# A change to a kernel

A Trainium2 kernel in raw Bass. Each change is traced through the code before it is run; then its result is given, and at the end why.

## The inputs

From the reference program:

~~~python
kernel_name = 'mk_perceiver_d1_seqx_r4_199f71'
~~~

The reference program's inputs, by name, type and shape:

~~~text
x: float32 [32, 64, 512]
ctx_2048: float32 [32, 256, 512]
mask_BxS2_bk0: bool [32, 256]
L0_attn_wq_a_w: float32 [384, 512]
L0_attn_wq_a_b: float32 [384]
L0_attn_q_norm_w: float32 [384]
L0_attn_wq_b_w: float32 [3072, 384]
L0_attn_wq_b_b: float32 [3072]
L0_attn_wkv_a_w: float32 [192, 512]
L0_attn_wkv_a_b: float32 [192]
L0_attn_kv_norm_w: float32 [128]
L0_attn_wkv_b_w: float32 [4096, 128]
L0_attn_wo_w: float32 [512, 2048]
L0_attn_wo_b: float32 [512]
L0_ffn_gate_w: float32 [512, 8]
L0_ffn_up_w: float32 [512, 2048]
L0_ffn_down_w: float32 [2048, 512]
L0_ffn_expert_weight: float32 [512, 512]
L0_ffn_ln_gamma: float32 [512]
L0_ffn_ln_beta: float32 [512]
~~~

## The kernel

This version passes the check below. Parts that the changes do not touch are left out, as marked.

~~~python
from contextlib import ExitStack
import concourse.bass as bass
from concourse import mybir
F32 = mybir.dt.float32
F32R = mybir.dt.float32r
BF16 = mybir.dt.bfloat16
U8 = mybir.dt.uint8
U16 = mybir.dt.uint16
ALU = mybir.AluOpType
ACT = mybir.ActivationFunctionType
AX_X = mybir.AxisListType.X
P = 128
BATCH, SEQ, HID, CTX = 32, 64, 512, 256
TOK = BATCH * SEQ
PAIRS = TOK // P
KH = HID // P
HEADS, QLR, KVLR, NOPE, ROPE, VD = 16, 384, 128, 128, 64, 128
KQ = QLR // P
QKD = NOPE + ROPE
ZW = QLR + KVLR + ROPE
QUADS, BLK = 4, 32
ZBLK = KQ + 2
ZB = QUADS * ZBLK * BLK
HP = HEADS // 2
VECTORS = HEADS + KQ
INTER, NEXP = 2048, 8
# ... lines 27 to 46 left out
class Area:
    def __init__(self, nc, stage, at, end):
        self.nc, self.stage, self.at, self.end = nc, stage, at, end
    def __call__(self, name, shape, dt=F32):
        t = self.nc.alloc_sbuf_tensor_at(self.stage + "_" + name, shape, dt, offset=self.at)
        self.at += room(shape, dt)
        assert self.at <= self.end, (name, self.at, self.end)
        return t
    def pair(self, name, shape):
        return self(name + "_hi", shape, F32R), self(name + "_lo", shape, F32R)
WQ_COLS = HEADS * QKD
RAW_A, RAW_B = 2 * HEADS * P + KQ * WQ_COLS + 6 * HID, 10 * HID
OVER_X = 10
class Memory:
    def __init__(self, nc):
        def at(name, shape, offset, dt=F32):
            return nc.alloc_sbuf_tensor_at("m_" + name, shape, dt, offset=offset)
        low = -(-nc.sbuf_base // 64) * 64
        base, top = low + 7168, 229344
        self.low = Area(nc, "m", low, base)
        end = top - 1792
        kept = Area(nc, "m", end, top)
        self.vec_rows, self.vec_cols = kept("vec_rows", [VECTORS + HP, P]), kept("vec_cols", [P, VECTORS])
        self.ident = kept("ident", [P, P])
        self.causal = kept("causal", [P, HEADS // 4 * 32])
        self.q_bias, self.rope_bias = kept("q_bias", [P, HEADS]), kept("rope_bias", [P, HP])
        self.neg_half, self.eps = kept("neg_half", [P, 4]), kept("eps", [P, 4])
        self.bias_cols = at("bias_cols", [P, HEADS, 35], low)
        self.bias_rows = at("bias_rows", [P, P], low + room([P, HEADS, 35]))
        tile = room([P, HID])
        half = room([P, HEADS * P])
        wq, wvo = room([P, KQ, WQ_COLS]), room([P, HEADS, HID])
        self.raw = at("raw", [P, RAW_A + RAW_B], base)
        self.keys_raw = self.raw[:, 0:HEADS * P].rearrange("p (h c) -> p h c", h=HEADS)
        self.values_raw = self.raw[:, HEADS * P:2 * HEADS * P].rearrange("p (h c) -> p h c", h=HEADS)
        self.wq_raw = self.raw[:, 2 * HEADS * P:2 * HEADS * P + KQ * WQ_COLS].rearrange("p (k n) -> p k n", k=KQ)
        self.out_raw = self.raw[:, 2 * HEADS * P + KQ * WQ_COLS:].rearrange("p (h n) -> p h n", h=HEADS)
        unit = [P, 6 * HEADS // 4 * 32]
        self.sc, self.pT_hi = at("sc", unit, base), at("pT_hi", unit, base, F32R)
        self.pT, self.pT_lo = at("pT", unit, base + room(unit)), at("pT_lo", unit, base + room(unit), F32R)
        self.by_sin1 = at("by_sin1", [P, 4 * P], base + 2 * room(unit))
        assert 2 * room(unit) + room([P, 4 * P]) <= half
        self.oT_hi = at("oT_hi", [P, HEADS // 4, 4 * P], base + half, F32R)
        self.wq_lo = at("wq_lo", [P, KQ, WQ_COLS], base + 2 * half, F32R)
        self.wvo_lo = at("wvo_lo", [P, HEADS, HID], base + 2 * half + wq, F32R)
        tail = base + 2 * half + wq + wvo
        self.x_tiles = tail - OVER_X * tile
        ctx = tail + (PAIRS - OVER_X) * tile
        self.loads = Area(nc, "m", tail, ctx)
        self.contexts = Area(nc, "x", ctx, ctx + 8 * KH * tile)
        self.rest = Area(nc, "x", ctx + 8 * KH * tile, end)
        self.wq_hi = at("wq_hi", [P, KQ, WQ_COLS], ctx, F32R)
        self.wvo_hi = at("wvo_hi", [P, HEADS, HID], ctx + wq, F32R)
        a = ctx + wq + wvo
        self.after = (a, end)
        def over(name, shape, offset, dt=F32):
            return nc.alloc_sbuf_tensor_at("f_" + name, shape, dt, offset=offset)
        def weight(name, shape, hi, lo):
            return (over(name + "_hi", shape, hi, F32R), over(name + "_raw", shape, lo), over(name + "_lo", shape, lo, F32R))
        self.up = weight("up", [P, KH, INTER], ctx, base + 2 * half)
        self.down = weight("down", [P, KI, HID], ctx + wq, base + 2 * half + wq)
        up = room([P, KH, INTER])
        quad, part, z_in = 4 * tile, KH // 2 * room([P, 4 * P]), room([P, 4, ZW + ROPE])
        self.x2 = over("x2", [P, 4, HID], tail)
        self.x_in = over("x_in", [P, 4 * QUADS, KH, BLK], a)
        self.xn = over("xn", [P, HID], tail + z_in)
        ex = room([P, KH, NEXP + HID])
        ex_at = a + quad
        self.ex = weight("ex", [P, KH, NEXP + HID], ex_at, ex_at + ex)
        self.h = over("h", [P, 2, 512], low)
        start, slots = ex_at + 2 * ex, 6 * tile
        self.hT = ([over(f"hT_hi{n}", [P, 4 * P], start + n * tile, F32R) for n in range(6)],
                   [over(f"hT_lo{n}", [P, 4 * P], base + n * tile, F32R) for n in range(6)])
        self.y = [over("y0", [P, HID], tail + quad), over("y1", [P, HID], base + slots),
                  over("y2", [P, HID], low + 2 * tile), over("y3", [P, HID], base + slots + tile)]
        self.gamma = over("gamma", [P, HID], start + slots)
        self.beta = over("beta", [P, HID], start + slots + tile)
        xnT_hi = over("xnT_hi", [P, KH, 4 * P], start + slots + 2 * tile, F32R)
        assert start + slots + 2 * tile + quad <= end
        self.row = over("row", [P, HID], start + slots + 2 * tile + quad)
# ... lines 127 to 135 stand in the diff
        self.top, self.scale = free("top", [P, 4, 8]), free("scale", [P, 4])
class Banks:
    def __init__(self, nc, ctx):
        (self.turn0, self.free, self.score, self.prob, self.turn1, self.read, self.z0, self.z1) = (
            ctx.enter_context(nc.psum_tensor("b_" + n, [P, 512], F32))
            for n in "turn0 free score prob turn1 read z0 z1".split())
        self.ring = [self.turn0, self.free, self.score, self.prob]
def stage_x(nc, ctx, A, scratch, mem, banks, w):
    sb, pair = mem.rest, mem.rest.pair
    x_all = nc.alloc_sbuf_tensor_at("x_x_all", [P, PAIRS, HID], F32, offset=mem.x_tiles)
    RING = 4
    ctxT = mem.contexts("ctxT", [P, RING, KH, 2 * CTX])
    ctx_in = mem.contexts("ctx_in", [P, RING, KH, HID])
    ident = mem.ident
    w_hi = sb("w_hi", [P, KH, ZW], F32R)
    w_raw = nc.alloc_sbuf_tensor_at("x_w_raw", [P, KH, ZW], F32, offset=sb.at)
    w_lo = sb("w_lo", [P, KH, ZW], F32R)
    zbuf = sb("zbuf", [P, 2, ZB])
    zblk = zbuf[:, :, 0:ZB - KVLR].rearrange("p a (r k j) -> p a r k j", r=QUADS, k=ZBLK - 1)
    zb = sb("zb", [P, 2, ZW])
    junk = sb("junk", [P, QLR])
    rope_tmp = sb("rope_tmp", [P, 2, ROPE])
    small = sb("small", [P, 2 * ROPE + ZW + KVLR])
    cos, sin = small[:, 0:ROPE], small[:, ROPE:2 * ROPE]
    qkv_b, kv_w = small[:, 2 * ROPE:2 * ROPE + ZW], small[:, 2 * ROPE + ZW:]
    neg_half = mem.neg_half
    stats = [sb("stats0", [P, 6]), sb("stats1", [P, 6])]
    mean_var = [sb("mean_var0", [P, 2]), sb("mean_var1", [P, 2])]
    var_eps = [sb("var_eps0", [P, 1]), sb("var_eps1", [P, 1])]
    rstd = [sb("rstd0", [P, 1]), sb("rstd1", [P, 1])]
    shift = [sb("shift0", [P, 1]), sb("shift1", [P, 1])]
    negmax = sb("negmax", [P, 1])
    esum = sb("esum", [P, 1])
    rinv = sb("rinv", [P, 1])
    rvalid = sb("rvalid", [P, 1])
    ssq = sb("ssq", [P, 2])
    q_var = sb("q_var", [P, 2])
    q_rstd = sb("q_rstd", [P, 2])
    xnT1 = [pair("xnT1a", [P, KH, P]), pair("xnT1b", [P, KH, P])]
    xn1 = sb("xn1", [P, HID])
    probs = sb("probs", [P, CTX])
    pT = sb("pT", [P, CTX // P, P])
    xnT0 = sb("xnT0", [P, KH, P])
    xn0 = sb("xn0", [P, HID])
    picks = sb("picks", [P, PAIRS + CTX // P, P], U16)
    mask_u8 = sb("mask_u8", [BATCH, CTX], U8)
    b_turn0, b_turn1, b_score, b_prob, b_read = banks.turn0, banks.turn1, banks.score, banks.prob, banks.read
    b_z = [banks.z0, banks.z1]
    s = {n: ctx.enter_context(nc.semaphore("x_" + n)) for n in (
        "x_loaded0 x_loaded1 x_loaded2 x_loaded3 x_loaded4 x_loaded5 masks_loaded small_loaded w_loaded ctxT_first0 ctxT_first1 "
        "ctxT_loaded0 ctxT_loaded1 ctxT_loaded2 ctxT_loaded3 ctx_loaded0 ctx_loaded1 ctx_loaded2 ctx_loaded3 x1_first x1_rest "
        "z_stored0 z_stored1 pool_setup consts masks_built w_hi w_lo "
        "stats0 var0 eps0 rstd0 shift0 norm0 turned0 xT0 stats1 var1 eps1 rstd1 shift1 norm1 turned1 xT1_hi xT1_lo "
        "scored maxed exped inverted validated p_turned pT "
        "read x1_done z_made z_biased squared q_var q_rstd q_scaled z_parts z_kv z_rope").split()}
    x_t = A["x"].rearrange("(t b) s d -> t (b s) d", b=2)
    x1_t = scratch["x1"].rearrange("(t p) d -> t p d", p=P)
    z_t = scratch["z"].rearrange("(t p) d -> t p d", p=P)
    mask_rows = picks[:, PAIRS:].bitcast(BF16).rearrange("p a n -> p (a n)")
    XR = 6
    QUERIES_AT = (11, 12, 12, 13, 13, 13)
    ZH = ZW // 2
    def has(p):
        return 0 <= p < PAIRS
    def slots(slot):
        for p in range(PAIRS):
            slot(p, p % 2)
    def write_z(eng, p, par):
        eng.wait_ge(s["z_kv"], p + 1)
        eng.wait_ge(s["z_rope"], p + 1)
        eng.wait_ge(s["q_scaled"], p + 1)
        eng.dma_start(z_t[p], zbuf[:, par]).then_inc(s[f"z_stored{par}"], 16)
    def sync(sp):
        def load_x(p):
            if p >= XR:
                sp.wait_ge(s[f"x_loaded{p % XR}"], 16 * (p // XR))
            sp.dma_start(x_all[:, p], x_t[p]).then_inc(s[f"x_loaded{p % XR}"], 16)
        def load_ctxT(p):
            if p >= RING:
                sp.wait_ge(s["scored"], p - RING + 1)
# ... lines 216 to 270 left out
    def gpsimd(pool):
# ... lines 272 to 294 left out
        def rotate(p, par):
# ... lines 296 to 304 left out
            twice = [rope_tmp[:, n, :].rearrange("p (q j) -> p q j", j=BLK).unsqueeze(1).broadcast_to([P, 2, 2, BLK]) for n in range(2)]
# ... lines 306 to 323 left out
    def scalar(act):
        a = nc.scalar
        flat = "p k n -> p (k n)"
        def norm(k, p, dst, src):
            act.wait_ge(s[f"shift{k}"], p + 1)
            act.wait_ge(s[f"turned{k}"], p)
            a.activation(dst[:], src, ACT.Identity, scale=rstd[k][:], bias=shift[k][:]).then_inc(s[f"norm{k}"], 1)
        def turned0(p):
            act.wait_ge(s["turned0"], p + 1)
            act.wait_ge(s["scored"], p)
            a.copy(xnT0[:].rearrange(flat), b_turn0[:]).then_inc(s["xT0"], 1)
        def turned1_hi(p, par):
# ... lines 336 to 338 left out
            a.copy(xnT1[par][0][:].rearrange(flat), b_turn1[:]).then_inc(s["xT1_hi"], 1)
# ... lines 340 to 344 left out
        def turned_probs(p):
            act.wait_ge(s["p_turned"], p + 1)
            act.wait_ge(s["read"], p)
            a.copy(pT[:].rearrange(flat), b_prob[:, 0:CTX]).then_inc(s["pT"], 1)
# ... lines 349 to 382 left out
    def vector(dve):
# ... lines 384 to 386 left out
        def split(lo, src, hi, done):
            v.tensor_tensor(lo, src, hi.bitcast(F32), ALU.subtract).then_inc(done, 1)
# ... lines 389 to 475 left out
    def tensor(pe):
        t = nc.tensor
        def turn(dst, src, n=KH):
# ... lines 479 to 489 left out
        def project(p, par):
# ... lines 491 to 494 left out
            for n in range(2):
                pe.wait_ge(s["z_biased"], 2 * p)
                cols = slice(ZH * n, ZH * n + ZH)
                for k in range(KH):
                    mm = mm3(nc, b_z[n][:, 0:ZH], (xnT1_hi[:, k], xnT1_lo[:, k]), (w_hi[:, k, cols], w_lo[:, k, cols]),
                             k == 0, k == KH - 1)
                mm.then_inc(s["z_made"], 1)
        def score(p):
# ... lines 503 to 509 left out
            for k in range(KH):
                if p == 0 and k % 2 == 0:
                    pe.wait_ge(s[f"ctxT_first{k // 2}"], 16)
                for b in range(2):
                    rows = slice(SEQ * b, SEQ * b + SEQ)
                    mm = t.matmul(b_score[rows, 0:CTX], xnT0[:, k, rows], ctxT[:, p % RING, k, CTX * b:CTX * b + CTX],
                                  start=False, stop=k == KH - 1)
# ... lines 517 to 550 left out
        return dict(read=read, project=project, turn1=turn1)
# ... lines 552 to 554 left out
    def over(eng):
        for par in range(2):
            eng.wait_ge(s[f"z_stored{par}"], 8 * PAIRS)
    return dict(sync=sync, gpsimd=gpsimd, scalar=scalar, vector=vector, tensor=tensor,
                tiles_stored=tiles_stored, over=over, s=s)
def stage_m(nc, ctx, A, scratch, mem, banks, w, x):
# ... lines 561 to 570 left out
    assert PARTS == QUADS and QB == BLK
    def sem_set(names):
        return {n: ctx.enter_context(nc.semaphore("m_" + n)) for n in names.split()}
# ... lines 574 to 576 left out
    z_in = load("z_in", [P, PARTS * T4, ZBLK, BLK])
# ... lines 578 to 594 left out
    def part(c):
# ... lines 596 to 598 left out
    z_loaded = ctx.enter_context(nc.semaphore("m_z_loaded"))
    kv_loaded = ctx.enter_context(nc.semaphore("m_kv_loaded"))
    KV_LOADS, Z_LOADS = 16 * PARTS, 32 * PARTS
    def load_z(sp, g):
        for r in range(QUADS):
            wide = (ZBLK - 1) * BLK
            sp.dma_start(z_in[part(r), :, 0:ZBLK - 1].rearrange("p n k j -> p n (k j)"),
                         z_rows[g][:, :, wide * r:wide * r + wide]).then_inc(z_loaded, 16)
            sp.dma_start(z_in[part(r), :, ZBLK - 1], z_rows[g][:, :, ZB - KVLR + BLK * r:ZB - KVLR + BLK * r + BLK]).then_inc(z_loaded, 16)
    def load_kv(sp, g):
        for c in range(PARTS):
            sp.dma_start(kv_raw[part(c)], z_values[g, c][:, :, ZB - KVLR:]).then_inc(kv_loaded, 16)
# ... lines 611 to 638 left out
    def sync(sp):
# ... lines 640 to 648 left out
        def store_x2(g):
            sp.wait_ge(s["x2_done"], T4 * UNITS * (g + 1))
            for c in range(PARTS):
                sp.dma_start(x2_t[g, c], x1[part(c)]).then_inc(s["x2_stored"], 16)
# ... lines 653 to 659 left out
        def load_x1(g):
            for c in range(PARTS):
                sp.dma_start(x1[part(c)], x1_t[g, c]).then_inc(s["x1_loaded"], 16)
# ... lines 663 to 682 left out
    def gpsimd(pool):
# ... lines 684 to 686 left out
        for c in range(PARTS):
            rows = causal[part(c)].rearrange("p (h k) -> p h k", k=QB)
# ... lines 689 to 699 left out
        def latent(g, k):
            pool.wait_ge(s["zq_hi"], KQ * g + k + 1)
            q.tensor_tensor(zT_lo[:, k], zT[:, k], zT_hi[:, k].bitcast(F32), ALU.subtract).then_inc(s["zq_lo"], 1)
# ... lines 703 to 725 left out
    def scalar(act):
        a = nc.scalar
        def latent(g, k):
# ... lines 729 to 731 left out
            a.copy(zT_hi[:, k], zT[:, k]).then_inc(s["zq_hi"], 1)
        def values(g):
            act.wait_ge(kv_loaded, KV_LOADS * (g + 1))
            act.wait_ge(s["pv"], UNITS * g)
            a.copy(kv_hi[:], kv_raw[:]).then_inc(s["kv_hi"], 1)
# ... lines 737 to 741 left out
        def probs(u):
            act.wait_ge(s["p_turned"], u + 1)
            act.wait_ge(s["pv"], u)
            a.copy(pT_hi[:], pT[:]).then_inc(s["pT_hi"], 1)
        def out(u):
            act.wait_ge(s["pv"], u + 1)
            act.wait_ge(s["projected"], T4 * u)
            for c in (2, 3, 0, 1):
                a.copy(of_part(oT_hi, c), b_o[c][:].rearrange("p (t h q) -> p t h q", t=T4, h=HU)).then_inc(s["oT_hi"], 1)
# ... lines 751 to 778 left out
    def vector(dve):
        v = nc.vector
        def split(lo, src, hi, done):
            v.tensor_tensor(lo, src, hi.bitcast(F32), ALU.subtract).then_inc(done, 1)
# ... lines 783 to 833 left out
        def shift(u):
# ... lines 835 to 838 left out
            v.tensor_tensor(rows, rows, mx[:].rearrange("p b w h -> p (b w h)").unsqueeze(2).broadcast_to([P, BLOCKS, QB]),
                            ALU.subtract).then_inc(s["shifted"], 1)
# ... lines 841 to 907 left out
    def tensor(pe):
# ... lines 909 to 946 left out
        def weigh(g, u, last=False):
# ... lines 948 to 952 left out
            for b in range(2):
                for n, (kv, p) in enumerate(((kv_hi, pT_lo), (kv_lo, pT_hi), (kv_hi, pT_hi))):
                    for k in range(2):
                        cols = slice(2 * P * b + P * k, 2 * P * b + 2 * P)
                        of = slice(3 * P * b + 2 * P * k, 3 * P * b + 2 * P + P * k)
                        for c in range(PARTS):
                            mm = t_.matmul(b_o[c][:, cols], kv[part(c), 2 * b + k], p[part(c), of],
                                           start=n == 0 and k == 0, stop=n == 2 and k == 1)
            mm.then_inc(s["pv"], 1)
        def scores(g, u):
# ... lines 963 to 972 left out
            for b in range(2):
                for k in range(2):
                    for h in range(2):
                        for c in range(PARTS):
                            t_.matmul(b_s[h][part(c), cols(b, k)], keys_all[:, 0, 2 * b + k, c], queries(qT[:, h::2], b, k, c),
                                      start=b == 0 and k == 0, stop=False)
            for b in range(2):
                for k in range(2):
                    for h in range(2):
                        for c in range(PARTS):
                            of = slice(SEQ * h, SEQ * h + SEQ)
                            mm = t_.matmul(b_s[h][part(c), cols(b, k)], keys_all[of, 1, 2 * b + k, c], queries(qpe[of], b, k, c),
# ... lines 985 to 1021 left out
class Weights:
# ... lines 1023 to 1030 left out
    def __init__(self, nc, ctx, A, mem, banks):
# ... lines 1032 to 1034 left out
        self.s = {n: ctx.enter_context(nc.semaphore("w_" + n)) for n in
                  "vec_loaded keys_loaded raw_loaded last_loaded turned cols cleared filled hi lo biased q_bias rope".split()}
# ... lines 1037 to 1050 left out
    def load_raw(self, sp, first, n, done):
        sp.dma_start(self.mem.raw[:, first:first + n], self.A["attn_raw"][:, first:first + n]).then_inc(self.s[done], 16)
# ... lines 1053 to 1063 left out
    def turn_vectors(self, pe):
        pe.wait_ge(self.s["vec_loaded"], 16)
        self.nc.tensor.transpose(self.banks.free[:, 0:VECTORS + HP], self.vec_rows[:],
                                 self.mem.ident[0:VECTORS + HP, 0:VECTORS + HP]).then_inc(self.s["turned"], 1)
# ... lines 1068 to 1084 left out
    def columns(self, dve):
        dve.wait_ge(self.s["turned"], 1)
# ... lines 1087 to 1113 left out
    def scalar(self, act):
# ... lines 1115 to 1120 left out
        def values_hi(j):
            act.wait_ge(s["filled"], self.KEY_FILLS + j + 1)
            a.copy(mem.wvo_hi[:, j], self.bank(self.KEY_FILLS + j)[:]).then_inc(s["hi"], 1)
        return dict(keys_hi=keys_hi, values_hi=values_hi)
    def vector(self, dve):
        v, s, mem = self.nc.vector, self.s, self.mem
        def keys_lo(f):
            dve.wait_ge(s["hi"], f + 1)
            k, cols = f % KQ, self.key_cols(f)
            v.scalar_tensor_tensor(mem.wq_lo[:, k, cols], self.bank(f)[:], self.q_norm[:, k:k + 1], mem.wq_hi[:, k, cols].bitcast(F32),
                                   ALU.mult, ALU.subtract).then_inc(s["lo"], 1)
        def bias():
            dve.wait_ge(s["biased"], 2)
            turned = self.banks.free[:, P:2 * P].rearrange("p (c n) -> p c n", c=4)[:, :, 0:HEADS // 4]
            v.tensor_copy(mem.q_bias[:].rearrange("p (a c) -> p c a", c=4), turned).then_inc(s["q_bias"], 1)
        def values_lo(j):
            f = self.KEY_FILLS + j
            dve.wait_ge(s["hi"], f + 1)
            v.tensor_tensor(mem.wvo_lo[:, j], self.bank(f)[:], mem.wvo_hi[:, j].bitcast(F32), ALU.subtract).then_inc(s["lo"], 1)
        return dict(keys_lo=keys_lo, bias=bias, values_lo=values_lo)
    def gpsimd(self, pool):
        g, s, mem = self.nc.gpsimd, self.s, self.mem
        def rope_scaled(n):
            pool.wait_ge(s["raw_loaded"], 16 * self.RAW_LOADS)
            pool.wait_ge(s["cols"], 3)
            raw = mem.wq_raw[:, :, self.rope_cols(n)]
            g.tensor_tensor(raw, raw, self.q_norm.unsqueeze(2).broadcast_to([P, KQ, HEADS * ROPE // self.ROPE_ROUNDS]),
# ... lines 1148 to 1151 left out
        def rope_lo(n):
            pool.wait_ge(s["rope"], 3 + 2 * n)
            g.tensor_tensor(mem.wq_lo[:, :, self.rope_cols(n)], mem.wq_raw[:, :, self.rope_cols(n)],
                            mem.wq_hi[:, :, self.rope_cols(n)].bitcast(F32), ALU.subtract).then_inc(s["rope"], 1)
        return dict(rope_scaled=rope_scaled, rope_hi=rope_hi, rope_lo=rope_lo)
def stage_f(nc, ctx, A, scratch, out, mem, banks, m):
# ... lines 1158 to 1165 left out
    def sem_set(names):
        return {n: ctx.enter_context(nc.semaphore("f_" + n)) for n in names.split()}
    up_hi, up_raw, up_lo = mem.up
    down_hi, down_raw, down_lo = mem.down
    ex_hi, ex_raw, ex_lo = mem.ex
    x_in, row, xnT_raw = mem.x_in, mem.row, mem.xnT_raw
    x2, xn, h, y, gamma, beta = mem.x2, mem.xn, mem.h, mem.y, mem.gamma, mem.beta
    xnT_hi, xnT_lo = mem.xnT
# ... lines 1174 to 1182 left out
    xn_rows = scratch["x1"].rearrange("(g j c i) d -> g j i c d", j=T4, c=QUADS, i=BLK)
    def quad(r):
        return slice(BLK * r, BLK * r + BLK)
# ... lines 1186 to 1190 left out
    s = sem_set("x2_loaded row_loaded small out_stored xn_stored x_in_loaded stats0 var0 eps0 rstd0 norm0 "
                "stats1 var1 eps1 rstd1 scaled1 turned xT_hi xT_lo up relu squared h_hi h_lo "
# ... lines 1193 to 1208 left out
    for c in range(UP_CHUNKS):
        parts[f"up{c}"] = (cols_of(up_hi, c), cols_of(up_raw, c), cols_of(up_lo, c), [(cols_of(up_raw, c), up_t[c])])
# ... lines 1211 to 1215 left out
    w_loaded = [ctx.enter_context(nc.semaphore(f"f_w_loaded{n}")) for n in range(FLIGHT)]
    loaded_after = [16 * sum(len(chunks[d][3]) for d in range(c % FLIGHT, c + 1, FLIGHT)) for c in range(CHUNKS)]
    def sync(sp):
# ... lines 1219 to 1222 left out
        def block_row(g, j):
            if g > 1 and j == 0:
                sp.wait_ge(s["turned"], T4 * g)
            sp.dma_start(xn_t[g, j], xn[:]).then_inc(s["xn_stored"], 16)
            sp.wait_ge(s["xn_stored"], 16 * (rows_before(g, j) + 1))
            for r in range(QUADS):
                sp.dma_start(x_in[quad(r), QUADS * j:QUADS * j + QUADS].rearrange("p c k n -> p c (k n)"),
# ... lines 1230 to 1244 left out
        def groups():
            for g in range(GROUPS):
                if g:
                    sp.wait_ge(s["out_done"], T4 * g)
                    sp.dma_start(out_t[g - 1], x2[:]).then_inc(s["out_stored"], 16)
                    sp.wait_ge(s["out_stored"], 16 * g)
                    load_x2(g)
                if g < LAST:
                    load_row(g + 1, 0)
                    for j in range(T4):
                        sp.wait_ge(s["norm0"], T4 * (g + 1) + j + 1)
                        if j + 1 < T4:
                            load_row(g + 1, j + 1)
                        block_row(g + 1, j)
            for j in range(T4):
                sp.wait_ge(s["out_done"], T4 * LAST + j + 1)
                sp.dma_start(out_t[LAST][:, j], x2[:, j]).then_inc(s["out_stored"], 16)
            sp.wait_ge(s["out_stored"], 16 * (LAST + T4))
        return dict(load_x2=load_x2, load_weights=load_weights, load_small=load_small, second_x2=second_x2, groups=groups)
    def gpsimd(pool):
        q = nc.gpsimd
        def rsqrt(k, g):
            pool.wait_ge(s[f"var{k}"], T4 * (g + 1))
            q.tensor_tensor(ve[k][:], mv[k][:, :, 1], eps[:], ALU.add).then_inc(s[f"eps{k}"], 1)
            pool.wait_ge(s[f"eps{k}"], g + 1)
            q.tensor_tensor(rstd[k][:], ve[k][:], neg_half[:], ALU.pow).then_inc(s[f"rstd{k}"], 1)
        def rsqrt_row(g, j):
            pool.wait_ge(s["var0"], T4 * g + j + 1)
            q.tensor_tensor(ve[0][:, j:j + 1], mv[0][:, j, 1:2], eps[:, 0:1], ALU.add).then_inc(s["eps0"], 1)
            pool.wait_ge(s["eps0"], rows_before(g, j) + 2)
            q.tensor_tensor(rstd[0][:, j:j + 1], ve[0][:, j:j + 1], neg_half[:, 0:1], ALU.pow).then_inc(s["rstd0"], 1)
        def rsqrt_last(j):
            pool.wait_ge(s["var1"], T4 * LAST + j + 1)
            q.tensor_tensor(ve[1][:, j:j + 1], mv[1][:, j, 1:2], eps[:, 0:1], ALU.add).then_inc(s["eps1"], 1)
            pool.wait_ge(s["eps1"], LAST + j + 1)
            q.tensor_tensor(rstd[1][:, j:j + 1], ve[1][:, j:j + 1], neg_half[:, 0:1], ALU.pow).then_inc(s["rstd1"], 1)
        def low_part(g, c):
            k = KI * g + c
            if k == 0:
                pool.wait_ge(m["s"]["pv"], m["ALL"])
            if k == 4:
                pool.wait_ge(m["s"]["projected"], 4 * m["ALL"])
            pool.wait_ge(s["h_hi"], k + 1)
            q.tensor_tensor(hT_lo[k % 6][:], h[:, k % 2], hT_hi[k % 6][:].bitcast(F32), ALU.subtract).then_inc(s["h_lo"], 1)
        def add_beta(g, j):
            pool.wait_ge(s["small"], 32)
            if g:
                pool.wait_ge(s["x2_loaded"], 16 * (g + 1))
            else:
                pool.wait_ge(s["norm0"], T4)
            q.tensor_tensor(x2[:, j], x2[:, j], beta[:], ALU.add).then_inc(s["x2_beta"], 1)
        def group(g):
            for c in range(KI):
                low_part(g, c)
                first = 11 if g else 6
                if 10 <= c < 10 + T4 and g < LAST:
                    rsqrt_row(g + 1, c - 10)
                if first <= c < first + T4:
                    add_beta(g, c - first)
            if g < LAST:
                rsqrt(1, g)
            else:
                for j in range(T4):
                    rsqrt_last(j)
        def groups():
            for g in range(GROUPS):
                group(g)
        return dict(rsqrt=rsqrt, groups=groups)
    def scalar(act):
        a = nc.scalar
        def round_weights(c):
            hi, raw, _, _ = chunks[c]
            if ORDER[c] == "ex":
                act.wait_ge(m["s"]["projected"], 4 * m["ALL"])
            act.wait_ge(w_loaded[c % FLIGHT], loaded_after[c])
            a.copy(hi, raw).then_inc(s["w_hi"], 1)
        def turned(g, j):
            act.wait_ge(s["turned"], j + 1)
            a.copy(xnT_hi[:, :, P * j:P * j + P], first_t[j][:].rearrange("p (k n) -> p k n", k=KH)).then_inc(s["xT_hi"], 1)
        def turned_row(g, k):
# ... lines 1325 to 1331 stand in the diff
            if k >= 2:
                act.wait_ge(s["h_lo"], k - 1)
            a.activation(h[:, k % 2], bank_u(k)[:], ACT.Relu).then_inc(s["relu"], 1)
        def h_round(g, c):
            k = KI * g + c
            act.wait_ge(s["squared"], k + 1)
            if k >= 6:
                act.wait_ge(s["down"], steps_done(k - 6))
            a.copy(hT_hi[k % 6][:], h[:, k % 2]).then_inc(s["h_hi"], 1)
        def weigh(g, j):
            act.wait_ge(s["sum2"], T4 * g + j + 1)
            if g:
                act.wait_ge(s["out_done"], T4 * g)
            a.activation(y[j][:, 0:HALF], b_e[:, NEXP:NEXP + HALF], ACT.Copy, scale=scale[:, j:j + 1]).then_inc(s["weighted"], 1)
            a.activation(y[j][:, HALF:], b_g[:, 0:HALF], ACT.Copy, scale=scale[:, j:j + 1]).then_inc(s["weighted"], 1)
        def chunk(g, c):
            relu(g, c)
            h_round(g, c)
            if c in EXPERT:
                weigh(g, EXPERT[c])
        def tail(g):
            if g < LAST:
                for k in range(KH):
                    turned_row(g + 1, k)
        def groups():
            for g in range(1, GROUPS):
                for c in range(KI):
                    chunk(g, c)
                tail(g)
        return dict(round_weights=round_weights, turned=turned, relu=relu, h_round=h_round, chunk=chunk, tail=tail, groups=groups)
    def vector(dve):
        v = nc.vector
        def var(k, g, j, src):
            v.bn_stats(stats[k][:, j], src).then_inc(s[f"stats{k}"], 1)
            dve.wait_ge(s[f"stats{k}"], T4 * g + j + 1)
            v.bn_aggr(mv[k][:, j], stats[k][:, j]).then_inc(s[f"var{k}"], 1)
        def first_var(g, j):
            if g:
                dve.wait_ge(s["row_loaded"], 16 * (rows_before(g, j) + 1))
                var(0, g, j, row[:])
            else:
                dve.wait_ge(s["x2_loaded"], 16)
                var(0, g, j, x2[:, j])
        def norm0(g, j):
            dve.wait_ge(s["rstd0"], 1)
            if j:
                dve.wait_ge(s["turned"], j)
            v.tensor_scalar(xn[:], x2[:, j], mv[0][:, j, 0:1], rstd[0][:, j:j + 1],
                            ALU.subtract, ALU.mult).then_inc(s["norm0"], 1)
        def norm_row(g, j):
            dve.wait_ge(s["rstd0"], rows_before(g, j) + 2)
            dve.wait_ge(s["turned"], T4)
            if rows_before(g, j):
                dve.wait_ge(s["xn_stored"], 16 * rows_before(g, j))
            v.tensor_scalar(xn[:].rearrange("p (r k n) -> p r k n", r=QUADS, k=KH), row[:].rearrange("p (k r n) -> p r k n", k=KH, r=QUADS),
                            mv[0][:, j, 0:1], rstd[0][:, j:j + 1], ALU.subtract, ALU.mult).then_inc(s["norm0"], 1)
        def turn_row(g, k):
# ... lines 1389 to 1398 stand in the diff
            v.tensor_tensor(lo, raw, hi.bitcast(F32), ALU.subtract).then_inc(s["w_lo"], 1)
        def turned(g, j):
            dve.wait_ge(s["xT_hi"], T4 * g + j + 1)
            tok = slice(P * j, P * j + P)
            v.tensor_tensor(xnT_lo[:, :, :, tok], first_t[j][:].rearrange("p (a k n) -> p a k n", a=2, k=KH // 2),
                            xnT_hi[:, :, tok].bitcast(F32).rearrange("p (a k) n -> p a k n", a=2), ALU.subtract).then_inc(s["xT_lo"], 1)
        def square(g, c):
            k = KI * g + c
            dve.wait_ge(s["relu"], k + 1)
            v.tensor_tensor(h[:, k % 2], h[:, k % 2], h[:, k % 2], ALU.mult).then_inc(s["squared"], 1)
        def gate(g, j):
            dve.wait_ge(s["expert"], T4 * g + j + 1)
            v.max(top[:, j], b_e[:, 0:NEXP]).then_inc(s["top"], 1)
            dve.wait_ge(s["top"], T4 * g + j + 1)
            if g:
                dve.wait_ge(s["weighted"], 2 * T4 * g)
            v.tensor_tensor(scale[:, j:j + 1], top[:, j, 0:1], top[:, j, 1:2], ALU.add).then_inc(s["sum2"], 1)
        def add_down(g, j):
            dve.wait_ge(s["down"], STEPS * g + STEPS - T4 + j + 1)
            dve.wait_ge(s["weighted"], 2 * (T4 * g + j + 1))
            v.tensor_tensor(y[j][:], b_d[j][:], y[j][:], ALU.add).then_inc(s["summed"], 1)
            dve.wait_ge(s["summed"], T4 * g + j + 1)
            if g:
                dve.wait_ge(s["eps1"], g)
            var(1, g, j, y[j][:])
        def scale_gamma(g, j):
            dve.wait_ge(s["small"], 32)
            dve.wait_ge(s["var1"], T4 * g + j + 1)
            v.scalar_tensor_tensor(y[j][:], y[j][:], mv[1][:, j, 0:1], gamma[:], ALU.subtract, ALU.mult).then_inc(s["scaled1"], 1)
        def finish(g, j):
            dve.wait_ge(s["x2_beta"], T4 * (g + 1))
            dve.wait_ge(s["rstd1"], g + 1 if g < LAST else LAST + j + 1)
            dve.wait_ge(s["scaled1"], T4 * g + j + 1)
            v.scalar_tensor_tensor(x2[:, j], y[j][:], rstd[1][:, j:j + 1], x2[:, j],
                                   ALU.mult, ALU.add).then_inc(s["out_done"], 1)
        def chunk(g, c):
            square(g, c)
            if g and c < T4:
                scale_gamma(g - 1, c)
            if g and T4 <= c < 2 * T4:
                finish(g - 1, c - T4)
            if 11 <= c < 11 + T4 and g < LAST:
                norm_row(g + 1, c - 11)
            if 10 <= c < 10 + T4 and g < LAST:
                first_var(g + 1, c - 10)
            if c in EXPERT:
                gate(g, EXPERT[c])
        def tail(g):
            if g < LAST:
                for k in range(KH):
                    turn_row(g + 1, k)
            for j in range(T4):
                if g < LAST:
                    split_row(g + 1, j)
                add_down(g, j)
                if g == LAST:
                    scale_gamma(g, j)
                    if j:
                        finish(g, j - 1)
            if g == LAST:
                finish(g, T4 - 1)
        def groups():
            for g in range(1, GROUPS):
                for c in range(KI):
                    chunk(g, c)
                tail(g)
        return dict(first_var=first_var, norm0=norm0, split_weights=split_weights, turned=turned, square=square,
                    chunk=chunk, tail=tail, groups=groups)
    def tensor(pe):
        t = nc.tensor
        def turn(g, j):
            pe.wait_ge(s["norm0"], T4 * g + j + 1)
            if g and j < 2:
                pe.wait_ge(s["weighted"], 2 * T4 * g)
            elif j:
                pe.wait_ge(s["xT_lo"], T4 * g + j - 1 if g else 1)
            for k in range(KH):
                last = t.transpose(first_t[j][:, P * k:P * k + P], xn[:, P * k:P * k + P], ident[:])
            last.then_inc(s["turned"], 1)
        def up(g, c):
            k = KI * g + c
            if c == 0:
                pe.wait_ge(s["xT_lo"], T4 * (g + 1))
            if g == 0 and c % 2 == 0:
                pe.wait_ge(s["w_lo"], AT[f"up{c // 2}"] + 1)
# ... lines 1484 to 1486 left out
            for n in range(KH):
                mm = mm3(nc, bank_u(k)[:], (up_hi[:, n, cols], up_lo[:, n, cols]),
                         (xnT_hi[:, n], xnT_lo[:, n // 2, n % 2]), n == 0, n == KH - 1)
            mm.then_inc(s["up"], 1)
        def expert(g, j):
# ... lines 1492 to 1496 left out
            for k in range(KH):
                mm3(nc, b_e[:, 0:NEXP + HALF], (xnT_hi[:, k, cols], xnT_lo[:, k // 2, k % 2, cols]),
                    (ex_hi[:, k, 0:NEXP + HALF], ex_lo[:, k, 0:NEXP + HALF]), k == 0, k == KH - 1)
            for k in range(KH):
                mm = mm3(nc, b_g[:, 0:HALF], (xnT_hi[:, k, cols], xnT_lo[:, k // 2, k % 2, cols]),
                         (ex_hi[:, k, NEXP + HALF:], ex_lo[:, k, NEXP + HALF:]), k == 0, k == KH - 1)
# ... lines 1503 to 1519 left out
        def chunk(g, c):
            up(g, c)
# ... lines 1522 to 1539 left out
        return dict(turn=turn, up=up, chunk=chunk, tail=tail, groups=groups)
    return dict(s=s, sync=sync, gpsimd=gpsimd, scalar=scalar, vector=vector, tensor=tensor, CHUNKS=CHUNKS)
def program(nc, A, scratch, out):
    with ExitStack() as ctx:
        mem, banks = Memory(nc), Banks(nc, ctx)
        weights = Weights(nc, ctx, A, mem, banks)
        X = stage_x(nc, ctx, A, scratch, mem, banks, weights)
        M = stage_m(nc, ctx, A, scratch, mem, banks, weights, X)
        F = stage_f(nc, ctx, A, scratch, out, mem, banks, M)
        L = PAIRS - 1
        G, U = PAIRS // 4 - 1, HEADS * PAIRS // 16 - 1
        block = ctx.enter_context(nc.Block())
        @block.sync
        def _(sp):
# ... lines 1554 to 1561 left out
            X["over"](sp)
# ... lines 1563 to 1609 left out
        def _(act):
# ... lines 1611 to 1638 left out
            X["over"](act)
# ... lines 1640 to 1645 left out
            f["turned"](0, 0)
            f["turned"](0, 1)
            m["probs"](U - 1)
            f["turned"](0, 2)
            f["turned"](0, 3)
# ... lines 1651 to 1672 left out
        def _(dve):
# ... lines 1674 to 1703 left out
            X["over"](dve)
# ... lines 1705 to 1717 left out
            f["turned"](0, 0)
            f["norm0"](0, 1)
            m["residual"](G, U - 2, 0)
            f["turned"](0, 1)
# ... lines 1722 to 1724 left out
            f["turned"](0, 2)
            f["norm0"](0, 3)
            m["residual"](G, U - 2, 2)
            f["turned"](0, 3)
# ... lines 1729 to 1760 left out
        def _(pe):
# ... lines 1762 to 1795 left out
            pe.wait_ge(F["s"]["xT_lo"], 4)
# ... lines 1797 to 1800 left out
            f["up"](0, 0)
            f["up"](0, 1)
# ... lines 1803 to 1805 left out
            f["up"](0, 2)
# ... lines 1807 to 1830 left out
def laid_out(inputs):
    import numpy as np
    ctx = np.asarray(inputs["ctx_2048"])
# ... lines 1834 to 1838 left out
    return {
# ... lines 1840 to 1842 left out
        "ctx_rows": ctx.reshape(PAIRS, 2, 2, P, HID).transpose(0, 3, 1, 2, 4).reshape(PAIRS, P, KH, HID),
        "ctx_turned": ctx.reshape(PAIRS, 2, CTX, KH, P).transpose(0, 4, 3, 1, 2).reshape(PAIRS, P, KH, 2 * CTX),
# ... lines 1845 to 1868 left out
~~~

## The check

Each version is built for the chip and then run in the instruction-level simulator with its race detector on. The run must end, and the outputs must be finite and agree with the reference within bounds. A version can fail by a data race, a semaphore race, a deadlock, NaN or inf, wrong values, a read of memory that it has not written, or a refusal by the build. The simulator fills memory that was never written with NaN and refuses most reads of bytes that still belong to an earlier tile.

## Change 1, to the kernel above

~~~diff
--- before.py
+++ after.py
@@ -127,9 +127,8 @@
         assert start + slots + 3 * tile + quad <= end + room([VECTORS + HP, P])
         at_lo = base + 2 * half + up
         xnT_lo = over("xnT_lo", [P, 2, (ctx + up - at_lo) // 4], at_lo, F32R)
-        raw = over("xnT_raw", [P, 2, (ctx + up - at_lo) // 4], at_lo)
+        self.xnT_raw = [over(f"xnT_raw{n}", [P, KH // 2, 4 * P], at_lo + n * (ctx + up - at_lo)) for n in range(2)]
         self.xnT = (xnT_hi, xnT_lo[:, :, 0:part // 4].rearrange("p a (k n) -> p a k n", k=KH // 2))
-        self.xnT_raw = raw[:, :, 0:part // 4].rearrange("p a (k n) -> p a k n", k=KH // 2)
         free = Area(nc, "f", low + 3 * tile + 5 * room([P, 6 * HEADS // 4]), base)
         self.stats, self.mv = ([free(f"{name}{n}", [P, 4, width]) for n in range(2)] for name, width in (("stats", 6), ("mv", 2)))
         self.ve, self.rstd = ([free(f"{name}{n}", [P, 4]) for n in range(2)] for name in ("ve", "rstd"))
@@ -1325,7 +1324,7 @@
             act.wait_ge(s["turned"], T4 * g + k + 1)
             act.wait_ge(s["up"], KI * g)
             act.wait_ge(s["expert"], T4 * g)
-            a.copy(xnT_hi[:, k], xnT_raw[:, k // 2, k % 2]).then_inc(s["xT_hi"], 1)
+            a.copy(xnT_hi[:, k], xnT_raw[k // 2][:, k % 2]).then_inc(s["xT_hi"], 1)
         def relu(g, c):
             k = KI * g + c
             act.wait_ge(s["up"], k + 1)
@@ -1389,10 +1388,10 @@
             dve.wait_ge(s["x_in_loaded"], 16 * QUADS * T4 * g)
             dve.wait_ge(s["up"], KI * g)
             dve.wait_ge(s["expert"], T4 * g)
-            v.transpose(xnT_raw[:, k // 2, k % 2].rearrange("p (n i) -> p n i", i=BLK), x_in[:, :, k]).then_inc(s["turned"], 1)
+            v.transpose(xnT_raw[k // 2][:, k % 2].rearrange("p (n i) -> p n i", i=BLK), x_in[:, :, k]).then_inc(s["turned"], 1)
         def split_row(g, k):
             dve.wait_ge(s["xT_hi"], T4 * g + k + 1)
-            v.tensor_tensor(xnT_lo[:, k // 2, k % 2], xnT_hi[:, k].bitcast(F32), xnT_hi[:, k].bitcast(F32), ALU.subtract).then_inc(s["xT_lo"], 1)
+            v.tensor_tensor(xnT_lo[:, k // 2, k % 2], xnT_raw[k // 2][:, k % 2], xnT_hi[:, k].bitcast(F32), ALU.subtract).then_inc(s["xT_lo"], 1)
         def split_weights(c):
             dve.wait_ge(s["w_hi"], c + 1)
             hi, raw, lo, _ = chunks[c]
~~~

### Trace

1. The diff, hunk by hunk.
 - Memory: one tensor `xnT_raw` of shape `[P, 2, (ctx + up - at_lo) // 4]` at `at_lo`, with its cut view, becomes a list of two tensors `[P, KH // 2, 4 * P]` at `at_lo + n * (ctx + up - at_lo)`.
 - `turned_row`: the source of the ScalarE copy is indexed `xnT_raw[k // 2][:, k % 2]`.
 - `turn_row`: the VectorE transpose writes through the same new index.
 - `split_row`: the minuend changes from `xnT_hi[:, k].bitcast(F32)` to `xnT_raw[k // 2][:, k % 2]`. No semaphore or wait changes.

2. Addresses. In the old tensor, half 1 starts one middle-dimension step past half 0, which is `ctx + up - at_lo` bytes, so at `ctx + up`. The new n=0 is at `at_lo` and n=1 at `ctx + up`: the same bytes. Each new tensor takes 2 * 512 * 4 = 4096 bytes per partition.

3. Do those 4096 bytes run into a neighbour? `up` is 4 * 2048 * 4 = 32768 bytes and `wq` is 3 * 3072 * 4 = 36864. `at_lo` is `base + 2 * half + 32768`, and `down_lo` starts at `base + 2 * half + 36864`, so the gap is exactly 4096. On the hi side, `ctx + 32768` up to `down_hi` at `ctx + 36864` is again 4096. Both fit to the byte.

4. Names and shapes. `over` prefixes `f_`, giving the distinct names `f_xnT_raw0` and `f_xnT_raw1`. The dropped local `raw` has no other use in the printed lines after it. `stage_f` takes `mem.xnT_raw` as it comes, so a list works there. For k=0,1 the index is tensor 0, rows 0 and 1; for k=2,3 it is tensor 1, rows 0 and 1. Each slice is [P, 512]; as `(n i)` with i=32 it is [P, 16, 32], and `x_in[:, :, k]` is [P, 16, 32]. The shapes agree.

5. Is the new subtraction a legal instruction? Output `xnT_lo[:, k // 2, k % 2]` is F32R, the inputs are F32 and an F32 bitcast, all 512 wide, in SBUF and starting at partition 0. The Trainium skill's VectorE page warns of two SBUF inputs starting in different quadrants; both start in quadrant 0 here. The same form, `v.tensor_tensor(lo, raw, hi.bitcast(F32), ALU.subtract)`, stands in `split_weights`, where `mem.up` puts raw and lo at one offset.

6. Output and minuend occupy the same bytes. Does in-place operation corrupt them? The overlap is exact, with equal step, and each element is read before its own result is written. The VectorE page's overlap hazard concerns a shifted overlap in the two-port modes; `tensor_tensor` has none of those modes. This closes.

7. Who writes the minuend before it is read? For g+1=1, k=0: `turn_row` waits `up` >= 16 and `expert` >= 4, then transposes and raises `turned` from 4 to 5. ScalarE waits `turned` >= T4 * 1 + 0 + 1 = 5, copies raw to hi, and raises `xT_hi` to 5. `split_row(1, 0)` waits `xT_hi` >= 5. The VectorE page warns that the automatic DRAIN after every DVE op does not make a same-engine read after write safe; here the transpose reaches the subtraction through `turned`, ScalarE and `xT_hi`. For k=3 the values are 8 and 8, the same chain. ScalarE's read of raw is also finished before the in-place overwrite.

8. Next group, g+1=2: could `turn_row(2, k)` overwrite raw while `split_row(1, k)` still reads it? It waits `up` >= 32, which needs PE to have passed `pe.wait_ge(s["xT_lo"], T4 * (g + 1))` = 8 for g=1, after all four splits. The matmul reads of `xnT_lo` for group 1 are covered by `up` and `expert`. The last group repeats this.

9. Group 0 writes `xnT_lo` in `turned(0, j)` from PSUM, untouched. Its write precedes `turn_row(1, k)` through `xT_lo`, PE and `up`.

10. Values. The old minuend made the low part exactly 0 for groups after the first. The new one gives raw minus rounded raw, the residue that `mm3` is given as its low operand; group 0 forms the same quantity. It is finite and small, so accuracy improves rather than falls. `mm3` itself is left out.

11. Weighing: layout is byte-identical, and no wait is weakened. The riskiest new access is VectorE's read of `xnT_raw` in `split_row`, closed by `dve.wait_ge(s["xT_hi"], T4 * g + k + 1)`. The forecast is a pass.

Verdict before the run: it passes the check (chance of passing: 95 in 100).

### Result

The version passed the check.

## Why change 1 passed

A near version read memory that it had not written, or went out of bounds:

~~~text
RuntimeError: Attempt to read data for sbuf tensor f_x2_76 (id: 33) accessed memory that's potentially conflicting with
  - f_xnT_raw1_105 (line 103, 
~~~

From that version to this one:

~~~diff
--- before.py
+++ after.py
@@ -128,5 +128,5 @@
         at_lo = base + 2 * half + up
         xnT_lo = over("xnT_lo", [P, 2, (ctx + up - at_lo) // 4], at_lo, F32R)
-        self.xnT_raw = [over(f"xnT_raw{n}", [P, KH // 2, 4 * P], at_lo + n * (ctx + up - at_lo) // 2) for n in range(2)]
+        self.xnT_raw = [over(f"xnT_raw{n}", [P, KH // 2, 4 * P], at_lo + n * (ctx + up - at_lo)) for n in range(2)]
         self.xnT = (xnT_hi, xnT_lo[:, :, 0:part // 4].rearrange("p a (k n) -> p a k n", k=KH // 2))
         free = Area(nc, "f", low + 3 * tile + 5 * room([P, 6 * HEADS // 4]), base)
~~~

The easiest place to break was the start address of the second `xnT_raw` tensor. Here it is `at_lo + n * (ctx + up - at_lo)`, so n=1 begins at `ctx + up`, exactly where `xnT_lo` half 1 begins, and its 4096 bytes end where `down_hi` begins.

Call `base + 2 * half` B, with `room` taken as plain bytes since its lines are left out. `tail` is B + 36864 + 32768 = B + 69632, `ctx` is B + 81920, `ctx + up` is B + 114688 and `at_lo` is B + 32768. The span is 81920. The near version's `// 2` gives 40960 and starts the tensor at B + 73728, ending at B + 77824.

`x2` covers B + 69632 to B + 77824, so the tensor lay on its upper half, `x2[:, 2]` and `x2[:, 3]`. `turn_row` for k = 2 and 3 would write there while `x2` is still live, for `finish` and the output store. The message names `f_x2_76` and `f_xnT_raw1_105`; the instruction that read is not printed, likely one of the `x2` readers. The deciding rule, that the simulator refuses most reads of bytes that now belong to another tensor, comes from the message and the stated check. Corruption of `x2` on a chip was not run.

In the passing version, `split_row` reads each half after `xT_hi`, which follows `turned`, so the minuend is ordered too.

The trace in hindsight. Steps 2 and 3 decided it: they place n=1 at `ctx + up` and count 4096 bytes to the neighbour on each side, which is what the near version lost. Steps 7 and 8 close the ordering of the new read: 5 and 5 for k=0, 8 and 8 for k=3, then `up` at 32 and `xT_lo` at 8 before the overwrite. Step 3 did not place `x2`, the tensor that the wrong address hit. Step 10 leaves `mm3` unseen, and its claim that accuracy improves was not run as a comparison. Step 3 takes `room` as plain bytes, an unprinted line. The pass settles the doubts about bounds and the in-place subtraction in the simulator only.

To carry over. When one strided tensor is split into separately placed tensors, recompute each start address and end in bytes and compare them with every live tensor between the old halves, not only with the neighbours at the intended place.
